# A change to a kernel

A Trainium2 kernel in raw Bass. Each change is traced through the code before it is run; then its result is given, and at the end why.

## The inputs

From the reference program:

~~~python
kernel_name = 'mk_seq_postln_d1_jaxref_r4_9dc92a'
_drawn_inputs = setup_inputs
def setup_inputs(seed: int=0):
    np.random.seed(seed)
    _w = jnp.asarray
    def _L0_attn_setup():
        import jax, jax.numpy as jnp
        import numpy as np
        D_MODEL = 256
        D_STATE = 64
        EXPAND = 2
        D_INNER = D_MODEL * EXPAND
        DT_RANK = 32
        B, L = (4, 1024)
        key = jax.random.key(seed)
        ks = jax.random.split(key, 8)
        s = lambda fan_in: 1.0 / np.sqrt(fan_in)
        return {'x': jax.random.normal(ks[0], (B, L, D_MODEL), dtype=jnp.float32), 'W_in': jax.random.uniform(ks[1], (2 * D_INNER, D_MODEL), minval=-s(D_MODEL), maxval=s(D_MODEL)), 'conv_w': jax.random.uniform(ks[2], (D_INNER, 1, 4), minval=-s(4), maxval=s(4)), 'conv_b': jax.random.uniform(ks[3], (D_INNER,), minval=-s(4), maxval=s(4)), 'W_x': jax.random.uniform(ks[4], (DT_RANK + 2 * D_STATE, D_INNER), minval=-s(D_INNER), maxval=s(D_INNER)), 'W_dt': jax.random.uniform(ks[5], (D_INNER, DT_RANK), minval=-s(DT_RANK), maxval=s(DT_RANK)), 'b_dt': jax.random.uniform(ks[6], (D_INNER,), minval=-s(DT_RANK), maxval=s(DT_RANK)), 'W_out': jax.random.uniform(ks[7], (D_MODEL, D_INNER), minval=-s(D_INNER), maxval=s(D_INNER))}
    _L0_attn_in = _L0_attn_setup()
    def _L0_ffn_setup():
        import jax, jax.numpy as jnp
        import numpy as np
        E = 16
        K = 4
        NG = 4
        TG = 2
        SCALE = 2.5
        NORM_TOPK = True
        H = 256
        I = 128
        SH_I = I * 2
        B, S = (2, 512)
        key = jax.random.key(seed)
        ks = jax.random.split(key, 9)
        def w(k, shape, fan_in):
            return jax.random.normal(k, shape, jnp.float32) * (1.0 / np.sqrt(fan_in))
        return {'hidden_states': jax.random.normal(ks[0], (B, S, H), jnp.float32), 'gate_w': w(ks[1], (E, H), H), 'gate_bias': jnp.zeros((E,), jnp.float32), 'Wg': w(ks[2], (E, I, H), H), 'Wu': w(ks[3], (E, I, H), H), 'Wd': w(ks[4], (E, H, I), I), 'Ws_g': w(ks[5], (SH_I, H), H), 'Ws_u': w(ks[6], (SH_I, H), H), 'Ws_d': w(ks[7], (H, SH_I), SH_I)}
    _L0_ffn_in = _L0_ffn_setup()
    _d = {'L0_attn_x': _L0_attn_in['x'], 'L0_attn_W_in': _L0_attn_in['W_in'], 'L0_attn_conv_w': _L0_attn_in['conv_w'], 'L0_attn_conv_b': _L0_attn_in['conv_b'], 'L0_attn_W_x': _L0_attn_in['W_x'], 'L0_attn_W_dt': _L0_attn_in['W_dt'], 'L0_attn_b_dt': _L0_attn_in['b_dt'], 'L0_attn_W_out': _L0_attn_in['W_out'], 'L0_ffn_gate_w': _L0_ffn_in['gate_w'], 'L0_ffn_gate_bias': _L0_ffn_in['gate_bias'], 'L0_ffn_Wg': _L0_ffn_in['Wg'], 'L0_ffn_Wu': _L0_ffn_in['Wu'], 'L0_ffn_Wd': _L0_ffn_in['Wd'], 'L0_ffn_Ws_g': _L0_ffn_in['Ws_g'], 'L0_ffn_Ws_u': _L0_ffn_in['Ws_u'], 'L0_ffn_Ws_d': _L0_ffn_in['Ws_d']}
    _x0 = _d['L0_attn_x']
    _d['L0_attn_x'] = jax.random.normal(jax.random.fold_in(jax.random.key(seed), 1), (2, 2048, 256), dtype=_x0.dtype)
    del _x0
    return _d
def setup_inputs(seed=0):
    import zlib
    import numpy as np
    out = dict(_drawn_inputs(seed))
    spreads = {'L0_ffn_gate_bias': (0.0, 0.1)}
    factors = {'L0_attn_W_x': 6.592, 'L0_attn_W_dt': 6.322, 'L0_attn_b_dt': 5.03}
    for name, (base, spread) in spreads.items():
        noise = np.random.default_rng([zlib.crc32(name.encode()), seed]).standard_normal(out[name].shape)
        drawn = base * np.exp(spread * noise) if base else spread * noise
        out[name] = jnp.asarray(drawn.astype(out[name].dtype))
    for name, factor in factors.items():
        out[name] = (out[name] * factor).astype(out[name].dtype)
    return out
~~~

## The kernel

This version passes the check below. Parts that the changes do not touch are left out, as marked.

~~~python
import concourse.bass as bass
from concourse import mybir
from contextlib import ExitStack
P = 128
F32 = mybir.dt.float32
F32R = mybir.dt.float32r
BF16 = mybir.dt.bfloat16
I32 = mybir.dt.int32
ALU = mybir.AluOpType
ACT = mybir.ActivationFunctionType
AX_X = mybir.AxisListType.X
EPS = 1e-5
# ... lines 13 to 18 left out
def mamba_moe(nc, x_tok, x_T, w_in_T, conv_w, conv_b, w_x_T, w_dt_T, b_dt, w_out_T,
# ... lines 20 to 24 left out
    E, _, I = wg_T.shape
    SH = ws_d_T.shape[0]
    T = 512
    NT = N // T
    SUB = T // P
    KD, KI, KS = D // P, DI // P, SH // P
# ... lines 31 to 38 left out
    EARLY = (HT * T * TOP - E * (P - 1)) // P // (SUB * RING) * SUB * RING
    NTILES = -(-(N * TOP + E * (P - 1)) // P // (SUB * RING)) * SUB * RING
    FIRST_DONE = -(-(HT * T * TOP + E * (P - 1)) // P // (SUB * RING)) * SUB * RING
    MOST_DONE = -(-((NT - 1) * T * TOP + E * (P - 1)) // P // (SUB * RING)) * SUB * RING
    LISTED = (EARLY, NTILES - EARLY)
# ... lines 44 to 48 left out
    gu_hi_buf = nc.dram_tensor("gu_hi_buf", (P, E * KD * 2 * I), F32).ap()
    d_hi_buf = nc.dram_tensor("d_hi_buf", (P, E * D), F32).ap()
    with ExitStack() as ctx:
# ... lines 52 to 55 left out
        psum = ctx.enter_context(nc.psum_tensor("psum", [P, 8, T], F32))
# ... lines 57 to 77 left out
        segs = slice(LEAD, LEAD + NSEG)
# ... lines 79 to 88 left out
        raw_gu = sb("raw_gu", [P, E, KD, 2 * I], F32, p0)
# ... lines 90 to 121 left out
        before = p1sb("before", [P, NG, NG])
# ... lines 123 to 152 left out
        ew_gu_lo = p2sb("ew_gu_lo", [P, E, KD, 2 * I], F32R)
        ew_d_lo = p2sb("ew_d_lo", [P, E, D], F32R)
        tiles_in = p2sb("tiles_in", [P, RING, SUB, ROW])
        ew_gu_hi = p2sb("ew_gu_hi", [P, E, KD, 2 * I], F32R)
        g_act = p2sb("g_act", [P, SUB, I])
# ... lines 158 to 161 left out
        e_act = p2sb("e_act", [P, SUB, I])
# ... lines 163 to 174 left out
        assert LATE_IN * TOP * D <= E * KD * 2 * I
# ... lines 176 to 178 left out
        names = """w_in_x0_in w_in_x1_in w_in_z0_in w_in_z1_in w_x_in w_dt_in w_out_in gate_in w_sgu_in w_sd_in consts_in bias_in
# ... lines 180 to 185 left out
            logit_mm logit_out gate_mm gate_sum gate_exp route_step sel_done rank_mm routed sent0 sent1 sent2
            sgu_mm ssilu h_done sd_mm res_done
            raw_in0 raw_in1 table_step table_mm table_done pad_at_done pad_ready pads_out w_high w_low w_stored gu_hi_in d_hi_in
            tile_in0 tile_in1 tile_in2 tile_in3 t_mm t_h t_l gu_mm g_silu e_mul at_mm a_h a_l y_mm
            y_evac y_id_done y_sent0_0 y_sent1_0 y_sent2_0 y_sent3_0 y_sent0_1 y_sent1_1 y_sent4_1 y_sent5_1
            y_in0 y_in1 y_in2 y_in3 y_in4 y_in5 y_in6 y_in7 y_in8 y_in9 y_in10 y_in11 y_in12 y_in13 y_in14 y_in15
            y_in16 y_in17 y_in18 y_in19 y_paired y_total
            y_used0 y_used1 y_used2 y_used3 y_paired_dve y_summed last_step cut_done
            o_bn o_agg o_norm o_ready o_done o_done_dve stored""".split()
        s = {n: sem(n) for n in names}
        def at_least_alone(eng, name, n):
            if isinstance(n, int):
                return at_least(eng, name, n)
            n = eng.to_reg(n)
            eng.wait_ge(s["ones_ready"], 1)
            eng.wait_ge(s[name], n)
        def at_least(eng, name, n):
            if isinstance(n, int) and n <= 0:
                return
            eng.wait_ge(s[name], n)
# ... lines 206 to 212 stand in the diff
            return RING * j + u, u % RING, j + u // RING, u % 2
        def table_values(eng, table, q, most):
            return nc.values_load_multi_w_load_instructions(
                table[0:1, bass.ds(SUB * q, SUB)], engines=(eng.engine,), min_val=0, max_val=most,
                skip_runtime_bounds_check_because="the table is clamped to these bounds")[1]
        def quads_done(tokens):
            return min(-(-(-(-(tokens * TOP + E * (P - 1)) // P)) // SUB), NQ)
        def is_first(j, u):
            return isinstance(j, int) and j == 0 and u == 0
        EQS, BQ = EARLY // SUB, MOST_DONE // SUB
        HQ, HB = FIRST_DONE // SUB, FIRST_DONE // SUB // RING
        NB = NTILES // SUB // RING
        HG = HT
        assert NB - HG >= HB and EARLY < FIRST_DONE
        def half_of(j, u):
            return int((j if isinstance(j, int) else j.min_val) * RING + u >= HQ)
# ... lines 229 to 235 stand in the diff
        BESIDE = SUB * HG
        LATE_BLOCKS = range(SUB * HG, SUB * 2 * HG)
        MOST_BLOCKS, LAST_BLOCKS = LATE_BLOCKS[:SUB * (HG - 1)], LATE_BLOCKS[SUB * (HG - 1):]
        DIRECT = MOST_BLOCKS[0:2]
        ON_DVE = LAST_BLOCKS[-1]
        PAIRED = [*MOST_BLOCKS[2:], *LAST_BLOCKS]
        NORMS = ((0, BESIDE), (SUB * HG, SUB * (HG + 2)), (SUB * (HG + 2), SUB * 2 * HG))
        assert max(b - a for a, b in NORMS) <= NORMED
        ACT_NORMED = SUB * (2 * HG - 1)
        STORED_AT = {3: ((0, 4),), 7: ((4, 8),), 11: ((8, 12),), 23: ((12, 16), (16, 20), (20, 24)),
                     27: ((26, 28),)}
        STORES = sum(map(len, STORED_AT.values())) + 3
        def out_slot(j, u):
            if u >= NQ - 2:
                return RING + u - (NQ - 2)
            return u % RING if half_of(j, u) == 0 else u % 2
        def y_left(eng, j, u):
            q, slot, turn, par = quad(j, u)
            if isinstance(q, int) and q < 0:
                return
# ... lines 256 to 259 left out
        def out_free(eng, j, u):
            if u >= NQ - 2:
                return
            y_left(eng, j, u - (RING if half_of(j, u) == 0 or half_of(j, u - 2) == 0 else 2))
        def results_sent(eng, h, end):
            for b in range((RING, 2)[h]):
                at_least(eng, f"y_sent{b}_{h}", 16 * SUB * (end // RING if h == 0 else (min(end, NQ - 2) - HQ) // 2))
            for q in range(NQ - 2, end):
                at_least(eng, f"y_sent{out_slot(0, q)}_{h}", 16 * SUB)
        def late_slot(b):
            return SUB + b - SUB * HG
        def sum_of(g, i):
            return psum[:, 2 * (g - HG) + i // 2, (i % 2) * D:(i % 2 + 1) * D]
        GU_COLS, D_COLS = KD * 2 * I, D
        GU_PIECES, PIECES = E * GU_COLS // WCOLS, (E * GU_COLS + E * D_COLS) // WCOLS
        def piece(i, gu, d):
            if i < GU_PIECES:
                n = WCOLS // GU_COLS
                return gu[:, i * n:(i + 1) * n, :, :].rearrange("p e k i -> p (e k i)")
            n, i = WCOLS // D_COLS, i - GU_PIECES
            return d[:, i * n:(i + 1) * n, :].rearrange("p e d -> p (e d)")
# ... lines 281 to 296 stand in the diff
        def x_bank(c):
            return c % 2
        DT_BANK = 2
        SPARE_BANK = 6
        WARM_TILES = 3
        def dt_bank(t, c):
            if c < 2:
                return 4 + c
            return c - 2 if t == NT - 1 else 4 + c if t == 0 else 2 + c
        def z_bank(c):
            return 2 + c % 2
        def win_half(i):
            return slice(i * DI // 2, (i + 1) * DI // 2)
        block = ctx.enter_context(nc.Block())
        taps = cw_taps
        @block.sync
        def _(sp_):
            def load_x(t):
                at_least(sp_, "x_hi_done", t)
                at_least(sp_, "x_lo_done", t)
# ... lines 317 to 345 left out
            for e in range(E):
                for i, w in enumerate((wg_T, wu_T)):
                    sp_.dma_start(raw_gu[:, e, :, i * I:(i + 1) * I],
# ... lines 349 to 381 left out
            at_least(sp_, "table_done", 2)
# ... lines 383 to 410 left out
            def load_tiles(j, u):
                q, slot, turn, _ = quad(j, u)
                if isinstance(q, int) and q == EQS:
                    at_least(sp_, "pads_out", 16 * (1 + E))
                    rows_sent(NT)
                    at_least(sp_, "table_done", 4)
# ... lines 417 to 423 left out
                if q - 1 == HQ + LAG:
                    results_sent(sp_, 0, HQ)
                for g, i in block_beside(q - 1):
# ... lines 427 to 437 left out
            for g, i in block_beside(NQ - 1):
                load_results(g, i, i, g + 1)
            results_sent(sp_, 1, BQ)
            at_least(sp_, "gu_mm", NQ)
# ... lines 442 to 452 left out
        def _(pool):
# ... lines 454 to 499 left out
            def send(t, blocks=range(SUB)):
                at_least_alone(pool, "routed", t + 1)
# ... lines 502 to 533 left out
            def send_results(j, u):
# ... lines 535 to 538 left out
                at_least_alone(pool, "y_evac", q + 1)
# ... lines 540 to 551 left out
        def _(pe):
# ... lines 553 to 564 left out
            def z_proj(t, c):
                if c == 0:
                    at_least(pe, "dt_lo", t)
                elif c == 1:
                    at_least(pe, "gate_sum", t - 1)
                    at_least(pe, "routed", t - 2)
# ... lines 571 to 618 left out
            def gate(t):
# ... lines 620 to 625 left out
                if t == NT - 1:
                    at_least(pe, "routed", t)
# ... lines 628 to 638 left out
            def shared_up(t, i):
                at_least(pe, "res_done", 2 * t)
                at_least(pe, "h_done", KS * t + i)
                for j in range(2):
                    c = slice(j * SH + i * P, j * SH + (i + 1) * P)
# ... lines 644 to 647 left out
            def ranks(t, logits_read):
                at_least(pe, "sel_done", t + 1)
                at_least(pe, "routed", t)
# ... lines 651 to 657 left out
                if t == NT - 1:
                    at = end
                    for b in range(CUTS[-1]):
                        n = sum(cut > b for cut in CUTS)
                        mm = pe.matmul(psum[:, 3, at + (len(CUTS) - n) * E:at + len(CUTS) * E]
# ... lines 663 to 665 left out
            def shared_down(t, blocks=range(SUB)):
                at_least(pe, "h_done", KS * (t + 1))
                for b in blocks:
                    o = psum[:, 6 + b // 2, (b % 2) * D:(b % 2 + 1) * D]
                    for c in range(KS):
                        mm = pe.matmul(o, sh[:, c, b * P:(b + 1) * P], wsd[:, c, :], start=c == 0, stop=c == KS - 1)
                    if b % 2:
                        mm.then_inc(s["sd_mm"], 1)
            def table_mm(h):
                at_least(pe, "table_step", sum(TABLE_STEPS[:h + 1]))
                if h == 0:
                    at_least(pe, "dt_lo", NT)
                for i, v in enumerate((tile_ef, tile_row)):
                    mm = pe.matmul(table_bank(h, i), v[:, :], ident[:, 0:LISTED[h]], start=True, stop=True)
                mm.then_inc(s["table_mm"], 1)
# ... lines 681 to 698 left out
            def tile(t):
                dt_out(t, range(0, 2))
                if t > 1:
                    shared_down(t - 2, range(2, SUB))
# ... lines 703 to 724 left out
                shared_down(t - 1, range(0, 2))
# ... lines 726 to 745 left out
            z_proj(0, 2)
            x_proj(0, 3)
            z_proj(0, 3)
            spin(7)
            pe.wait_ge(s["w_x_in"], 48)
            dt_in(0)
            pe.wait_ge(s["wdt_h"], 1)
            pe.wait_ge(s["wdt_l"], 1)
            pe.wait_ge(s["dt_ones"], 1)
            first_tile()
            pe.wait_ge(s["tri_ready"], 1)
            pe.wait_ge(s["ones_ready"], 1)
            pe.wait_ge(s["wsgu_h"], 1)
            pe.wait_ge(s["wsgu_l"], 1)
            pe.wait_ge(s["w_sd_in"], 16)
            for t in range(1, NT - 1):
                tile(t)
            def tile_experts(q):
                return table_values(pe, tile_e, q, E - 1)
            def turn_x(j, u, ks=range(KD)):
# ... lines 766 to 773 stand in the diff
                        at_least(pe, "halo_in", KI * NT)
                    for i in range(SUB):
                        mm = pe.transpose(x_turned(q, k)[:, i * P:(i + 1) * P],
                                          tiles_in[:, slot, i, k * P:(k + 1) * P], ident[:, :])
                    mm.then_inc(s["t_mm"], 1)
            def gate_up(j, u, experts):
                q, slot, turn, par = quad(j, u)
                if is_first(j, u):
# ... lines 782 to 792 stand in the diff
                        pe.matmul(o, t_hi[par][:, k, r], w_hi, start=k == 0, stop=False)
                        pe.matmul(o, t_hi[par][:, k, r], w_lo, start=False, stop=False)
                        mm = pe.matmul(o, t_lo[par][:, k, r], w_hi, start=False, stop=k == KD - 1)
                mm.then_inc(s["gu_mm"], 1)
            def turn_act(j, u):
                q, slot, turn, par = quad(j, u)
                at_least(pe, "e_mul", q + 1)
                at_least(pe, "a_l", q)
                for i in range(SUB):
                    mm = pe.transpose(psum[:, 4, i * P:(i + 1) * P], e_act[:, i, :], ident[:, :])
                mm.then_inc(s["at_mm"], 1)
            def down(j, u, experts):
                q, slot, turn, par = quad(j, u)
                if is_first(j, u):
                    at_least(pe, "d_hi_in", 32)
                    at_least(pe, "res_done", 2 * NT)
                at_least(pe, "a_l", q + 1)
                at_least(pe, "y_evac", q)
                for i, e in enumerate(experts):
                    o = psum[:, 6 + i // 2, (i % 2) * D:(i % 2 + 1) * D]
                    r = slice(i * P, (i + 1) * P)
                    w_hi, w_lo = (w[:, bass.ds(e, 1), :].squeeze(1) for w in (ew_d_hi, ew_d_lo))
                    pe.matmul(o, a_hi[:, r], w_hi, start=True, stop=False)
                    pe.matmul(o, a_hi[:, r], w_lo, start=False, stop=False)
                    mm = pe.matmul(o, a_lo[:, r], w_hi, start=False, stop=True)
# ... lines 818 to 852 stand in the diff
                    ranks(NT - 1, NT)
            t = NT - 1
            dt_out(t, range(KI))
            table_mm(0)
            at_least(pe, "logit_out", t)
            ranks(t - 2, t - 1)
            shared_down(t - 2, range(2, SUB))
            shared_up(t - 1, 0)
            at_least(pe, "routed", t - 1)
            gate_turn(t - 1)
            out_proj_by_pairs(t)
            at_least(pe, "table_done", 2)
            turn_x(0, 0)
            shared_up(t - 1, 1)
            transposes(t)
            shared_down(t - 1)
            ranks(t - 1, t)
            gate_up(0, 0, tile_experts(0))
            gate(t)
            turn_x(0, 1)
# ... lines 873 to 875 left out
            down(0, NQ - 1, tile_experts(NQ - 1))
            for b in LATE_BLOCKS[:-1]:
# ... lines 878 to 884 left out
                if b == LAST_BLOCKS[0]:
                    at_least(pe, "y_evac", NQ)
# ... lines 887 to 892 left out
        def _(act):
            A = nc.scalar.activation
            def split_x(t):
# ... lines 896 to 898 left out
                A(x_hi[:, :, :], xT[:, :, :], ACT.Copy).then_inc(s["x_hi_done"], 1)
            def conv_in(t, chunks):
                for c in chunks:
# ... lines 902 to 905 left out
                    A(xc[:, c, :], psum[:, x_bank(c), :], ACT.Identity, bias=cbias[:, c:c + 1],
                      scale=taps[:, c, HALO:HALO + 1]).then_inc(s["x_evac"], 1)
                    A(halo_x[:, c, :], psum[:, x_bank(c), T - HALO:T], ACT.Copy).then_inc(s["halo_in"], 1)
            def silu_z(t, chunks):
                for c in chunks:
                    at_least(act, "z_mm", KI * t + c + 1)
                    at_least(act, "m_done", KI * (t - 1) + c + 1)
                    A(zs[:, c, :], psum[:, z_bank(c), :], ACT.Silu).then_inc(s["z_evac"], 1)
            def silu_xc(t, chunks):
                for c in chunks:
                    at_least(act, "halo_added", PAIRS * t + c // 2 + 1)
                    A(xc[:, c, :], xc[:, c, :], ACT.Silu).then_inc(s["xc_done"], 1)
            def dt_high(t):
                at_least(act, "wx_mm", t + 1)
                at_least(act, "wdt_mm", KI * t)
                A(dt[0:3 * R, :], psum[0:3 * R, DT_BANK, :], ACT.Copy).then_inc(s["dt_hi"], 1)
            def abs_part(t, chunks):
                for c in chunks:
                    at_least(act, "wdt_mm", KI * t + c + 1)
                    at_least(act, "y_done", PAIRS * t)
                    A(sp[:, c, :], psum[:, dt_bank(t, c), :], ACT.Abs).then_inc(s["abs_done"], 1)
            def log_part(t, chunks):
                for c in chunks:
                    at_least(act, "abs_done", KI * t + c + 1)
                    A(sp[:, c, :], sp[:, c, :], ACT.Exp, scale=-1.0).then_inc(s["exp_done"], 1)
                for c in chunks:
                    at_least(act, "exp_done", KI * t + c + 1)
                    A(sp[:, c, :], sp[:, c, :], ACT.Ln, bias=1.0).then_inc(s["ln_done"], 1)
            def normalize(t):
# ... lines 935 to 937 left out
                for b in range(SUB):
                    A(row[t % ROWS][:, b, 0:D], xtok[:, b, :], ACT.Identity, bias=shift[:, b:b + 1],
                      scale=rstd[:, b:b + 1]).then_inc(s["x1_done"], 1)
            def x1T_high(t):
                at_least(act, "sgu_mm", KS * t)
                at_least(act, "logit_mm", t)
                for k in range(KD):
                    at_least(act, "xt_mm", KD * t + k + 1)
                    A(x1T_hi[:, k, :], psum[:, 4 + k, :], ACT.Copy).then_inc(s["x1T_h"], 1)
            def gate_out(t):
                at_least(act, "logit_mm", t + 1)
                A(logits[:, :], psum[0:2 * E, 3, :], ACT.Copy).then_inc(s["logit_out"], 1)
            def gate_exp(t):
                at_least(act, "gate_sum", t + 1)
                A(score[:, :, :], score[:, :, :], ACT.Exp, scale=-1.0).then_inc(s["gate_exp"], 1)
            def shared_silu(t, i):
                at_least(act, "sgu_mm", KS * t + i + 1)
                A(sg[:, i, :], psum[:, 6, :], ACT.Silu).then_inc(s["ssilu"], 1)
            def shared_weights_high():
                act.wait_ge(s["w_sgu_in"], 32)
                A(wsgu_hi[:, :, :], wsgu_f, ACT.Copy).then_inc(s["wsgu_h"], 1)
            def weights_high(i):
# ... lines 960 to 965 left out
                A(w_hi_now[:, :], piece(i, raw_gu, raw_d), ACT.Copy).then_inc(s["w_high"], 1)
# ... lines 967 to 981 left out
            def tile(t, more=True):
                gate_out(t - 1)
# ... lines 984 to 988 left out
                gate_exp(t - 1)
# ... lines 990 to 992 left out
                shared_silu(t - 1, 0)
# ... lines 994 to 999 left out
                shared_silu(t - 1, 1)
# ... lines 1001 to 1018 left out
            for i in range(2):
                for name, c in ((f"w_in_x{i}_in", win_half(i)), (f"w_in_z{i}_in", win_half(2 + i))):
                    act.wait_ge(s[name], 16)
                    A(win_hi[:, :, c], win_f[:, :, c], ACT.Copy).then_inc(s["win_h"], 1)
# ... lines 1023 to 1029 left out
            A(wdt[:, :], wdt_f, ACT.Copy).then_inc(s["wdt_h"], 1)
            silu_xc(0, range(0, 2))
            conv_in(0, range(3, KI))
            silu_z(0, range(3, KI))
            split_x(1)
            silu_xc(0, range(2, KI))
            dt_high(0)
            act.wait_ge(s["gate_in"], 16)
            A(gw_hi, gw[:, :, :], ACT.Copy).then_inc(s["gw_h"], 1)
            act.wait_ge(s["win_l"], 4)
            act.wait_ge(s["wdt_l"], 1)
            nc.scalar.preload_act_table_set("natural_log_exp_and_others")
            first_tile()
            act.wait_ge(s["wsgu_l"], 1)
            for t in range(1, NT - 1):
                tile(t, t < NT - 2)
            def x_high(j, u, k):
                q, slot, turn, par = quad(j, u)
                at_least(act, "t_mm", KD * q + k + 1)
                at_least(act, "gu_mm", q - 1)
                A(t_hi[par][:, k, :], x_turned(q, k), ACT.Copy).then_inc(s["t_h"], 1)
            def gate_silu(j, u):
# ... lines 1052 to 1058 stand in the diff
                at_least(act, "at_mm", q + 1)
                at_least(act, "y_mm", q)
                A(a_hi[:, :], psum[:, 4, :], ACT.Copy).then_inc(s["a_h"], 1)
            def result(j, u):
                q, slot, turn, par = quad(j, u)
                at_least(act, "y_mm", q + 1)
                out_free(act, j, u)
                at_least(act, "y_id_done", 2 * SUB * (q + 1))
                for i in range(SUB):
                    ins = A(y_out[out_slot(j, u)][:, i, :], psum[:, 6 + i // 2, (i % 2) * D:(i % 2 + 1) * D], ACT.Copy,
                            scale=y_w[:, q % IDS, i:i + 1])
                ins.then_inc(s["y_evac"], 1)
            def result_rows(j, u):
                q, slot, turn, par = quad(j, u)
                y_left(act, j, u - IDS)
                for i, e in enumerate(table_values(act, tile_e, q, E - 1)):
                    A(y_ids[:, q % IDS, i:i + 1], tiles_in[:, slot, i, bass.ds(D + E + e, 1)], ACT.Copy) \
                     .then_inc(s["y_id_done"], 1)
                    A(y_w[:, q % IDS, i:i + 1], tiles_in[:, slot, i, bass.ds(D + e, 1)], ACT.Copy) \
                     .then_inc(s["y_id_done"], 1)
            def store(first, end):
                at_least(act, "o_done", end)
                act.dma_start(out.rearrange("(n p) d -> p n d", p=P)[:, first:end, :],
                              res[:, first:end, :]).then_inc(s["stored"], 16)
            def out_norm(k):
                first, end = NORMS[k]
                at_least(act, "o_ready", k + 1)
                for b in range(first, min(end, ACT_NORMED)):
                    g, i = b // SUB, b % SUB
                    A(res[:, b, :], sum_of(g, i) if g >= HG else res[:, b, :], ACT.Identity,
                      bias=o_shift[k % 2][:, b - first:b - first + 1],
                      scale=o_rstd[k % 2][:, b - first:b - first + 1]).then_inc(s["o_done"], 1)
                    if b == NORMS[1][1] - 1:
                        for late in LAST_BLOCKS:
                            at_least(act, f"y_in{late_slot(late)}", 16)
                    for a, z in STORED_AT.get(b, ()):
# ... lines 1095 to 1134 stand in the diff
            log_part(t, range(0, 2))
            abs_part(t, range(2, KI))
            log_part(t, range(2, KI))
            gate_exp(t - 1)
            shared_silu(t - 1, 0)
            at_least(act, "wout_mm", 2 * NT)
            at_least(act, "w_stored", 16 * PIECES)
            at_least(act, "w_low", PIECES)
            for k in range(KD):
                x_high(0, 0, k)
            shared_silu(t - 1, 1)
# ... lines 1146 to 1153 stand in the diff
        @block.vector
        def _(dve):
            V = nc.vector
            def f32(ap):
                return ap.bitcast(F32)
            def inverse_root(v, half_bits, y, z, h, name, n):
                def then(ins):
                    nonlocal n
                    n = n + 1
                    ins.then_inc(s[name], 1)
                    dve.wait_ge(s[name], n)
                then(V.tensor_scalar(half_bits, v.bitcast(I32), 1, None, ALU.arith_shift_right))
                then(V.tensor_scalar(y.bitcast(I32), half_bits, -1.0, RSQRT_MAGIC, ALU.mult, ALU.add))
                then(V.scalar_tensor_tensor(z, v, -0.5, y, ALU.mult, ALU.mult))
                then(V.tensor_tensor(h, z, y, ALU.mult))
                V.scalar_tensor_tensor(z, h, 1.5, z, ALU.add, ALU.mult).then_inc(s[name], 1)
                n = n + 1
                then(V.scalar_tensor_tensor(y, h, 1.5, y, ALU.add, ALU.mult))
                then(V.tensor_tensor(h, z, y, ALU.mult))
                then(V.tensor_scalar(z, h, 1.5, 2.5, ALU.mult, ALU.add))
# ... lines 1174 to 1186 left out
            def conv_halo(t, i):
                at_least(dve, "conv_step", HALO * (KI * t + 2 * i + 2))
                at_least(dve, "halo_done", t + 1)
                c = slice(2 * i, 2 * i + 2)
# ... lines 1191 to 1196 left out
            def softplus(t, i):
                c = slice(2 * i, 2 * i + 2)
# ... lines 1199 to 1242 left out
            def shared_act(t, i):
                at_least(dve, "ssilu", KS * t + i + 1)
                at_least(dve, "sd_mm", 2 * t)
                V.tensor_tensor(sh[:, i, :], sg[:, i, :], psum[:, 7, :], ALU.mult).then_inc(s["h_done"], 1)
            def residual(t):
                at_least(dve, "x1_done", SUB * (t + 1))
                for h in range(2):
                    at_least(dve, "sd_mm", 2 * t + h + 1)
                    V.scalar_tensor_tensor(res[:, bass.ds(t * SUB + 2 * h, 2), :], row[t % ROWS][:, 2 * h:2 * h + 2, 0:D], 2.0,
                                           psum[:, 6 + h, :].rearrange("p (b d) -> p b d", d=D),
                                           ALU.mult, ALU.add).then_inc(s["res_done"], 1)
# ... lines 1254 to 1262 left out
            def gate_logits(t):
                dve.wait_ge(s["gate_mm"], t + 1)
                V.tensor_reduce(score[:, :, :], psum[:, 3, 0:2 * SUB * E].rearrange("p (b i e) -> p b e i", i=2, e=E),
                                axis=AX_X, op=ALU.add).then_inc(s["gate_sum"], 1)
            def route(t):
                done[0] = 0
                dve.wait_ge(s["gate_exp"], t + 1)
# ... lines 1270 to 1321 left out
            def place(t):
# ... lines 1323 to 1328 left out
                if t == NT - 1:
                    at = (3 * SUB + 1) * E
                    V.tensor_tensor(cut_counts[:, :, :], before_t.to_broadcast([P, len(CUTS), E]),
                                    psum[:, 3, at:at + len(CUTS) * E].rearrange("p (b e) -> p b e", e=E), ALU.add) \
# ... lines 1333 to 1337 left out
                V.tensor_scalar(row_id[t % ROWS][:, :, :], pos8[:, :, 0:TOP], 1.0, None, ALU.subtract).then_inc(s["routed"], 1)
# ... lines 1339 to 1359 left out
            def second_sizes():
                V.tensor_copy(pad_at[:, :], counts[0:1, NT, :]).then_inc(s["pad_at_done"], 1)
                at_least(dve, "table_mm", 1)
# ... lines 1363 to 1373 left out
                first = slice(LEAD, LEAD + E)
# ... lines 1375 to 1402 left out
            def table_out(h):
                at_least(dve, "table_mm", h + 1)
                for i, v in enumerate((tile_e, tile_at)):
                    first = sum(LISTED[:h])
                    V.tensor_copy(v[:, first:first + LISTED[h]], table_bank(h, i)).then_inc(s["table_done"], 1)
# ... lines 1408 to 1427 left out
            def tile(t, more=True):
                softplus(t, 0)
                if t > 1:
                    residual(t - 2)
                gate_logits(t - 1)
# ... lines 1433 to 1440 left out
                shared_act(t - 1, 0)
# ... lines 1442 to 1454 left out
                shared_act(t - 1, 1)
# ... lines 1456 to 1492 left out
            low, bias = slice(2 * R, 3 * R), slice(3 * R, KDT)
            V.tensor_tensor(wdt_f[bias, :], wdt_f[bias, :], f32(wdt[bias, :]), ALU.subtract).then_inc(s["wdt_step"], 1)
            V.tensor_scalar(wdt[bias, :], f32(wdt[bias, :]), ident[bias, 3 * R:3 * R + 1], None, ALU.mult) \
             .then_inc(s["wdt_step"], 1)
            dve.wait_ge(s["wdt_step"], 2)
            V.scalar_tensor_tensor(wdt[bias, :], wdt_f[bias, :], ident[bias, 3 * R + 1:3 * R + 2], f32(wdt[bias, :]),
                                   ALU.mult, ALU.add).then_inc(s["wdt_step"], 1)
            dve.wait_ge(s["wdt_step"], 3)
            V.tensor_tensor(wdt[low, :], wdt_f[low, :], f32(wdt[low, :]), ALU.subtract).then_inc(s["wdt_l"], 1)
            dt_low(0)
            dve.wait_ge(s["gw_h"], 1)
            V.tensor_tensor(gw_lo, gw[:, :, :], f32(gw_hi), ALU.subtract).then_inc(s["gw_l"], 1)
            dve.wait_ge(s["before_ready"], 1)
            dve.wait_ge(s["const_ready"], 3)
            dve.wait_ge(s["bias_in"], 16)
            dve.wait_ge(s["pre_zero"], 4)
            first_tile()
            for t in range(1, NT - 1):
                tile(t, t < NT - 2)
            def turned_low(j, u, k):
                q, slot, turn, par = quad(j, u)
                at_least(dve, "t_h", KD * q + k + 1)
                V.tensor_tensor(t_lo[par][:, k, :], x_turned(q, k), f32(t_hi[par][:, k, :]), ALU.subtract) \
# ... lines 1516 to 1522 stand in the diff
            def act_low(j, u):
                q, slot, turn, par = quad(j, u)
                at_least(dve, "a_h", q + 1)
                V.tensor_tensor(a_lo[:, :], psum[:, 4, :], f32(a_hi[:, :]), ALU.subtract).then_inc(s["a_l"], 1)
            def block_sum(g, i, u, n):
                x2 = res[:, bass.ds(SUB * g + i, 1), :].squeeze(1)
                y = y_in[u]
                at_least(dve, f"y_in{u}", 16 * n)
                V.tensor_tensor(y[:, 0:2, :], y[:, 0:2, :], y[:, 2:4, :], ALU.add).then_inc(s["y_paired_dve"], 1)
                at_least(dve, "y_paired_dve", SUB * g + i + 1)
                V.tensor_tensor(y[:, 0, :], y[:, 0, :], y[:, 1, :], ALU.add).then_inc(s["y_summed"], 1)
                at_least(dve, "y_summed", SUB * g + i + 1)
                V.tensor_tensor(x2, x2, y[:, 0, :], ALU.add).then_inc(s[f"y_used{u}"], 1)
                at_least_alone(dve, f"y_used{u}", n)
                b = SUB * g + i
                V.bn_stats(o_stats[:, b, :], x2).then_inc(s["o_bn"], 1)
            def aggregate(k, blocks):
                first = NORMS[k][0]
                for b in blocks:
                    at_least(dve, "o_bn", b + 1)
# ... lines 1543 to 1549 left out
                dve.wait_ge(s["o_norm"], steps + 1)
                if k >= 2:
                    at_least(dve, "o_done", NORMS[k - 2][1])
                rstd, shift = o_rstd[k % 2][:, 0:n], o_shift[k % 2][:, 0:n]
                inverse_root(o_var[:, 0:n], o_half_bits[:, 0:n], rstd, o_root_z[:, 0:n], o_root_h[:, 0:n],
                             "o_norm", steps + 1)
                V.scalar_tensor_tensor(shift, o_mv[:, 0:n, 0], -1.0, rstd, ALU.mult, ALU.mult) \
                 .then_inc(s["o_ready"], 1)
            def late(q):
                if q == LATE_GATE:
                    route(NT - 1)
                if q == LATE_GATE + 1:
                    pick(NT - 1)
                if q == LATE_GATE + 2:
                    choose(NT - 1)
                if q == LATE_RANKS:
                    place(NT - 1)
                if q == LATE_TABLE - 2:
                    second_sizes()
                if q == LATE_TABLE - 1:
# ... lines 1570 to 1604 stand in the diff
            place(t - 2)
            softplus(t, 0)
            gate_logits(t - 1)
            softplus(t, 1)
            for i in PIECES_OF[TABLE_TILE - 1]:
                weights_low(i)
            route(t - 1)
            shared_act(t - 1, 0)
            pick(t - 1)
            norm_in(t, range(0, 2))
            layer_norm(t)
            shared_act(t - 1, 1)
            at_least(dve, "w_stored", 16 * PIECES)
            for k in range(KD):
                turned_low(0, 0, k)
            choose(t - 1)
            x1T_low(t)
            place(t - 1)
            residual(t - 1)
            each_quad(iteration)
# ... lines 1625 to 1710 left out
~~~

## The check

Each version is built for the chip and then run in the instruction-level simulator with its race detector on. The run must end, and the outputs must be finite and agree with the reference within bounds. A version can fail by a data race, a semaphore race, a deadlock, NaN or inf, wrong values, a read of memory that it has not written, or a refusal by the build. The simulator fills memory that was never written with NaN and refuses most reads of bytes that still belong to an earlier tile.

## Change 1, to the kernel above

~~~diff
--- before.py
+++ after.py
@@ -206,7 +206,7 @@
         TABLE_STEPS = (10, 35)
         def table_bank(h, i):
             at = (3 * SUB + 1) * E + i * LISTED[h]
-            return psum[0:1, (2, 4)[h], at:at + LISTED[h]]
+            return psum[0:1, (2, 3)[h], at:at + LISTED[h]]
         NORM_STEPS = 11
         NQ = NTILES // SUB
         def quad(j, u):
@@ -229,7 +229,7 @@
         def each_quad(iteration):
             for q in range(NQ):
                 iteration(0, q)
-        LAG = 5
+        LAG = 4
         def block_beside(q):
             n = q - HQ - LAG
             return [(b // SUB, b % SUB) for b in range(BESIDE) if b * (NQ - HQ - LAG) // BESIDE == n]
@@ -281,16 +281,13 @@
         RAW_FIRST = E // 2
         PIECES_OF = [(0, 1, 2, 3), (4, 5, 6, 7), (8,), (9,), (10,), (11,)] + [()] * (NT - 6)
         assert sum(map(len, PIECES_OF)) == PIECES
-        def up_bank(q):
-            return 0 if q <= DEEP or (q - DEEP) % 2 == 0 else 2
+        UP = slice(0, 2)
         def x_turned(q, k):
-            if q >= DEEP + 2:
-                return psum[:, 5, :]
             return psum[:, 2 if k == 0 else 1 if q == 0 else 5, :]
         TABLE_TILE = HT + 2
         GU_FREE, D_FREE = (5, 13), 8
         LATE_GATE, LATE_RANKS, LATE_SENDS, LATE_TABLE = 0, 3, 3, 6
-        DEEP = 5
+        SETTLED = 5
         PADS_AT = (9, 10, 11, 11)
         HALO_STEPS = 5
         PAIRS = KI // 2
@@ -766,8 +763,6 @@
                 q, slot, turn, par = quad(j, u)
                 at_least(pe, f"tile_in{slot}", 16 * SUB * (turn + 1))
                 for k in ks:
-                    if q >= DEEP + 2:
-                        at_least(pe, "t_l", KD * q + k)
                     at_least(pe, "t_l", KD * (q - 1) + k + 1)
                     if is_first(j, u):
                         at_least(pe, "conv_step", HALO * KI * NT)
@@ -782,11 +777,9 @@
                     at_least(pe, "gu_hi_in", 48)
                     at_least(pe, "w_low", PIECES)
                 at_least(pe, "t_l", KD * (q + 1))
-                at_least(pe, "e_mul", q if q <= DEEP else q - 1)
-                if q == DEEP + 1:
-                    at_least(pe, "routed", NT)
+                at_least(pe, "e_mul", q)
                 for i, e in enumerate(experts):
-                    o = psum[:, up_bank(q) + i // 2, (i % 2) * 2 * I:(i % 2 + 1) * 2 * I]
+                    o = psum[:, UP.start + i // 2, (i % 2) * 2 * I:(i % 2 + 1) * 2 * I]
                     r = slice(i * P, (i + 1) * P)
                     for k in range(KD):
                         w_hi, w_lo = (w[:, bass.ds(e, 1), k, :].squeeze(1) for w in (ew_gu_hi, ew_gu_lo))
@@ -818,35 +811,18 @@
                 mm.then_inc(s["y_mm"], 1)
             def iteration(j, u):
                 q = u
-                if q < DEEP:
+                if q + 2 < NQ:
                     turn_x(j, u + 2)
-                    if q == 1:
-                        shared_down(NT - 1)
-                    if q >= 1:
-                        down(j, u - 1, tile_experts(q - 1))
-                    experts = tile_experts(q + 1)
-                    turn_act(j, u)
+                if q == 1:
+                    shared_down(NT - 1)
+                if q >= 1:
+                    down(j, u - 1, tile_experts(q - 1))
+                experts = tile_experts(q + 1) if q + 1 < NQ else None
+                turn_act(j, u)
+                if q == LATE_TABLE:
+                    table_mm(1)
+                if q + 1 < NQ:
                     gate_up(j, u + 1, experts)
-                else:
-                    if q + 2 < NQ:
-                        turn_x(j, u + 2, range(0, 1))
-                    if q + 1 < NQ:
-                        gate_up(j, u + 1, tile_experts(q + 1))
-                    if q == LATE_TABLE:
-                        at_least(pe, "a_l", q)
-                        table_mm(1)
-                    experts = tile_experts(q - 1)
-                    if q + 1 == NQ:
-                        turn_act(j, u)
-                    at_least(pe, "a_l", q)
-                    at_least(pe, "y_evac", q - 1)
-                    if q + 2 < NQ:
-                        turn_x(j, u + 2, range(1, KD))
-                    down(j, u - 1, experts)
-                    if q == LATE_TABLE:
-                        at_least(pe, "table_done", 4)
-                    if q + 1 < NQ:
-                        turn_act(j, u)
                 if q == 0:
                     shared_up(NT - 1, 1)
                 if q == LATE_RANKS:
@@ -1052,7 +1028,7 @@
                 q, slot, turn, par = quad(j, u)
                 at_least(act, "gu_mm", q + 1)
                 at_least(act, "e_mul", q)
-                A(g_act[:, :, :], psum[:, up_bank(q):up_bank(q) + 2, :].rearrange("p a (b i) -> p (a b) i", i=2 * I)[:, :, 0:I],
+                A(g_act[:, :, :], psum[:, UP, :].rearrange("p a (b i) -> p (a b) i", i=2 * I)[:, :, 0:I],
                   ACT.Silu).then_inc(s["g_silu"], 1)
             def act_high(j, u):
                 q, slot, turn, par = quad(j, u)
@@ -1095,40 +1071,28 @@
                         store(a, z)
             def iteration(j, u):
                 q = u
-                if q < DEEP:
-                    gate_silu(j, u)
-                    if q == 0:
-                        gate_out(NT - 1)
-                        for k in range(KD):
-                            x_high(j, u + 1, k)
-                        shared_silu(NT - 1, 0)
+                gate_silu(j, u)
+                if q == 0:
+                    gate_out(NT - 1)
+                    for k in range(KD):
+                        x_high(j, u + 1, k)
+                    shared_silu(NT - 1, 0)
+                if q + 2 < NQ:
                     for k in range(KD):
                         x_high(j, u + 2, k)
+                if q < SETTLED:
                     if q >= 1:
                         result(j, u - 1)
                     act_high(j, u)
                     result_rows(j, u)
-                    if q == 0:
-                        shared_silu(NT - 1, 1)
-                    if q == LATE_GATE:
-                        gate_exp(NT - 1)
                 else:
-                    if q == DEEP:
-                        gate_silu(j, u)
-                    else:
-                        act_high(j, u - 1)
-                    if q + 2 < NQ:
-                        x_high(j, u + 2, 0)
-                    if q > DEEP:
-                        result(j, u - 2)
-                    if q == DEEP:
-                        result_rows(j, u)
-                    if q + 1 < NQ:
-                        result_rows(j, u + 1)
-                    if q + 1 < NQ:
-                        gate_silu(j, u + 1)
-                    if q + 2 < NQ:
-                        x_high(j, u + 2, 1)
+                    result_rows(j, u)
+                    act_high(j, u)
+                    result(j, u - 1)
+                if q == 0:
+                    shared_silu(NT - 1, 1)
+                if q == LATE_GATE:
+                    gate_exp(NT - 1)
             t = NT - 1
             gate_out(t - 1)
             abs_part(t, range(0, 2))
@@ -1146,8 +1110,6 @@
             normalize(t)
             x1T_high(t)
             each_quad(iteration)
-            act_high(0, NQ - 1)
-            result(0, NQ - 2)
             result(0, NQ - 1)
             for k in range(len(NORMS)):
                 out_norm(k)
@@ -1516,7 +1478,7 @@
                  .then_inc(s["t_l"], 1)
             def weigh(j, u):
                 q, slot, turn, par = quad(j, u)
-                up = psum[:, up_bank(q):up_bank(q) + 2, :].rearrange("p a (b i) -> p (a b) i", i=2 * I)
+                up = psum[:, UP, :].rearrange("p a (b i) -> p (a b) i", i=2 * I)
                 at_least(dve, "g_silu", q + 1)
                 at_least(dve, "at_mm", q)
                 V.tensor_tensor(e_act[:, :, :], g_act[:, :, :], up[:, :, I:2 * I], ALU.mult).then_inc(s["e_mul"], 1)
@@ -1570,35 +1532,28 @@
                     second_rows()
                 if q == LATE_TABLE:
                     table_out(1)
-                for g, i in block_beside(q):
+            def sums(q, part):
+                for g, i in block_beside(q)[part]:
                     block_sum(g, i, i, g + 1)
             def iteration(j, u):
                 q = u
                 weigh(j, u)
-                if q < DEEP:
-                    if q == 0:
-                        for k in range(KD):
-                            turned_low(j, u + 1, k)
-                        gate_logits(NT - 1)
-                        shared_act(NT - 1, 0)
-                    if q == 1:
-                        residual(NT - 1)
+                if q == 0:
+                    for k in range(KD):
+                        turned_low(j, u + 1, k)
+                    gate_logits(NT - 1)
+                    shared_act(NT - 1, 0)
+                if q == 1:
+                    residual(NT - 1)
+                if q + 2 < NQ:
                     for k in range(KD):
                         turned_low(j, u + 2, k)
-                    act_low(j, u)
-                    if q == 0:
-                        shared_act(NT - 1, 1)
-                    late(q)
-                else:
-                    if q > DEEP:
-                        act_low(j, u - 1)
-                    if q + 1 == NQ:
-                        act_low(j, u)
-                    if q + 2 < NQ:
-                        turned_low(j, u + 2, 0)
-                    late(q)
-                    if q + 2 < NQ:
-                        turned_low(j, u + 2, 1)
+                sums(q, slice(1, None))
+                act_low(j, u)
+                if q == 0:
+                    shared_act(NT - 1, 1)
+                late(q)
+                sums(q, slice(0, 1))
             t = NT - 1
             table_out(0)
             residual(t - 2)
~~~

### Trace

**Step 1. The hunks in order.**
- `table_bank`: half 1 moves from PSUM bank 4 to bank 3.
- `LAG` 5 to 4: alters `block_beside`, and the trip where SP calls `results_sent(sp_, 0, HQ)`.
- `up_bank` is replaced by `UP`, banks 0 and 1. `x_turned` always uses bank 2 (k=0) and bank 5 (k=1). `DEEP` goes and `SETTLED = 5` comes.
- `turn_x`: an extra `t_l` wait goes.
- `gate_up`: always waits `e_mul >= q`; the `routed` wait goes.
- PE `iteration`: one order for all q; `table_mm(1)` sits after `turn_act(6)`; the waits on `a_l`, `y_evac` and `table_done` 4 go.
- ACT: `gate_silu` reads `UP`. Its `iteration` has one order, with `result_rows` first from q=5. The tail keeps only `result(0, NQ - 1)`.
- DVE: `weigh` reads `UP`. The block sums leave `late` and become `sums(q, part)`, with part `slice(1, None)` before `act_low` and part `slice(0, 1)` after `late`.

**Step 2. Constants.** N=4096, T=512, NT=8, SUB=4, E=16, TOP=4. The names `tile_in0..3` give RING=4. NORMS, `STORED_AT` and `y_in0..19` fit HT=HG=4. EARLY = (8192-2032)//128 = 48, a multiple of 16. NTILES = 144, so NQ=36. FIRST_DONE = 80, so HQ=20. EQS=12, BESIDE=16, LISTED=(48, 96).

**Step 3. Table half 1 in bank 3.** `at` is 13*16 = 208, and the two pieces cover columns 208 to 399, inside 512. Could this overwrite cut counts at column 208 that are still needed? `place(NT-1)` reads them in `late(3)`. `table_mm(1)` waits `at_least(pe, "table_step", sum(TABLE_STEPS[:h + 1]))`, 45, whose later steps come from DVE trips 4 and 5, after `place`. The gate logits were consumed at trip 0. `UP` now stays in banks 0 and 1, so nothing printed in the quad loop shares bank 3. Each matmul is a complete start-and-stop group, so the zero-region rule of the Trainium skill's PSUM page harms nothing.

**Step 4. Removed PE wait on `table_done` 4.** Does PE read the second half of `tile_e` unordered? The first such read is `tile_experts(12)` in trip 11. In trip 10, `turn_x(j, 12)` waits on `tile_in0`, whose load SP issues after `at_least(sp_, "table_done", 4)`. That chain orders the read. ACT's `result_rows(12)` follows `x_high(12)`, which waits on `t_mm` from the same turn.

**Step 5. PSUM reuse in the loop.** Trip 10: `turn_x(12)` waits `t_l >= KD*11+k+1`, so DVE has finished with tile 11 in that bank, and ACT's read precedes DVE's through `t_h`. `gate_up(11)` waits `e_mul >= 11`, so `weigh(10)` has read banks 0 and 1, and ACT's `gate_silu(10)` precedes that weigh through `g_silu`. `turn_act(10)` waits `a_l >= 10` before rewriting bank 4. `down(9)` waits `y_evac >= 9` for banks 6 and 7. All of these hold.

**Step 6. Engine order at a middle trip.** PE trip 10: turn 12, down 9, turn_act 10, gate_up 11. `down(9)` needs `result(8)`, which ACT issues in trip 9. `act_high(10)` needs `at_mm` 11 and `y_mm` 10; PE issues `down(9)` before `turn_act(10)`. `result(9)` needs `y_id_done` 80, produced by `result_rows` up to 9. `x_high(12)` needs `gu_mm` 11, already waited on by `gate_silu(10)`. There is no cycle. The last trip, 35, has no turn or gate_up; `act_high(35)` runs, then `result(34)`, and the tail runs `result(35)` after PE's `down(0, NQ - 1, ...)`.

**Step 7. Table step and DVE.** PE's `table_mm(1)` at trip 6 follows `e_mul >= 7`, which DVE issues after `late(5)`. DVE's `table_out(1)` in `late(6)` needs only that matmul. Does the route through `act_low(6)` block? It needs `at_mm` 7, before `table_mm(1)` on PE. No circle there.

**Step 8. `block_beside` with LAG 4.** NQ-HQ-LAG = 12. Blocks with `b * 12 // 16 == n`: n=0 gives 0 and 1; n=1 gives 2; n=2 gives 3; n=3 gives 4 and 5; n=11 gives 15. So trip 24 has [(0,0), (0,1)] and trip 35 has [(3,3)]. On SP, `q - 1 == HQ + LAG` means load 25, which waits for results of quads below 20. ACT makes `result(19)` in trip 20, and that does not need tile 25. The slot for block (1,0), loaded beside tile 28, is freed by DVE trip 24, which needs tiles only to 26. The loads can proceed.

**Step 9. Order of the sums.** Does `block_sum` tolerate being called out of block order? Its lines are `V.tensor_tensor(y[:, 0:2, :], ...).then_inc(s["y_paired_dve"], 1)` and then `at_least(dve, "y_paired_dve", SUB * g + i + 1)`. The semaphore counts calls, while the threshold is the block number plus one. They agree only if blocks are summed as 0, 1, 2 and so on.

Trips 0 to 23 call nothing, since n is negative, so `y_paired_dve` is 0 at trip 24. `sums(24, slice(1, None))` picks (0,1) first. `y_in1 >= 16` is met by its load. The pairing add raises `y_paired_dve` to 1. The next wait is for 0+1+1 = 2. The missing increment belongs to block (0,0), which `sums(24, slice(0, 1))` calls later on the same DVE queue, after `act_low` and `late`.

Might another engine supply it? Every printed increment of `y_paired_dve` is in `block_sum`, a DVE function; the name list has a separate `y_paired`. DVE sums in left-out lines lie after the quad loop on this same queue and cannot run first. DVE therefore stands still in trip 24.

**Step 10. Spread of the stop.** `act_low(24)` never runs, so `a_l` stays at 24. PE's `down(24)` waits `a_l >= 25` in trip 25 and stops. ACT then stops in turn, at `gate_silu(25)` or `act_high(25)` for lack of `e_mul` or `at_mm`. Pool and SP wait on their results. `y_summed` and `o_bn` carry the same in-order assumption but are not reached.

**Step 11. Weighing.** The bank move, the single `UP` pair and the dropped `table_done` wait all close. The reversed pair of sums meets a threshold that only a later instruction of the same queue can satisfy, on every schedule. No data race was found among the printed accesses before trip 24. The forecast is a hang at the first `block_sum` of trip 24.

Verdict before the run: it deadlocks (chance of passing: 3 in 100).

### Result

The version deadlocked.

~~~text
DeadlockException: Deadlock detected!
simulate(): machine quiescent with 13 timeline(s) still parked — deadlock:
  Core 0: DVE waits for an instruction of its own.
  Core 0: DVE is stuck at I-16046 (TensorTensor, kernel.py:1495): y_paired_dve (Sem245) is 1 and must be >= 2. DVE I-16054 (TensorTensor, kernel.py:1493) would add 1, but comes 4 instructions after this wait, on the same engine; 14 more instructions would add to it.
  Core 0: PL is stuck at I-2482 (EventSemaphore, just before kernel.py:539): y_evac (Sem209) is 24 and must be >= 25. ACT I-13311 (Activation, kernel.py:1044) would add 1, but comes 6 instructions after I-13303, where ACT is stuck; 11 more instructions would add to it.
  Core 0: SP is stuck at I-1213 (DMA
~~~

## Trying a fix

Step 9 found this: DVE's `y_paired_dve` is 1 and must be 2, and its own later I-16054 would add the missing 1. A repair has to supply block order within a trip; exchanging the two slices also restores `y_summed` and `o_bn`. The message is cut at SP.

~~~diff
--- before.py
+++ after.py
@@ -1549,10 +1549,10 @@
                     for k in range(KD):
                         turned_low(j, u + 2, k)
-                sums(q, slice(1, None))
+                sums(q, slice(0, 1))
                 act_low(j, u)
                 if q == 0:
                     shared_act(NT - 1, 1)
                 late(q)
-                sums(q, slice(0, 1))
+                sums(q, slice(1, None))
             t = NT - 1
             table_out(0)
~~~

Blocks now run 0 to 15 in order, so each block's threshold equals the calls made; the sums stay split around `act_low`. The first sum now precedes `act_low(24)`, but its load follows only tile 25's load and results below quad 20, none of which needs `act_low(24)`. No new buffer or count appears. The remaining risk is a fault after trip 24, in the left-out tail or the bank 3 accesses, that the hang hid. Chance of passing: 88 in 100.

The patched version passed the check.

The run confirms that block order was the fault and that the check finds no second one behind it; the patched version was not run on a chip. Block order is not the only repair, as the text before the run has it: thresholds that count the calls made would also end the hang. The accesses that the bank move changed, `table_mm(1)` and `table_out(1)`, belong to trip 6, so they did not lie behind the hang. The body of `load_results` is left out, so the statement of what the load of block (0,0) follows was not fully read from the code. It cures the fault and keeps the split and the rest of the change. In a trip with a single block it gives up a placement: `slice(0, 1)` takes that block, so its sum now precedes `act_low` instead of following `late`. The bank move and `LAG` were not tested alone.

## Why change 1 failed

The rule comes from `block_sum`: its semaphores count calls while its thresholds are block numbers, so blocks must be summed in ascending order. In the passing kernel, `for g, i in block_beside(q)` inside `late` walked the list in that order.

A chip would hang too, since the Trainium skill's PSUM page makes the VectorE queue strict FIFO; not run.

The trace in hindsight. The forecast was right, and Step 9 decided it. Step 3 is false in "nothing printed in the quad loop shares bank 3": `gate_logits(NT - 1)` reads `psum[:, 3, ...]` in trip 0, and `ranks(NT - 1, NT)` in trip 3 writes it. The order argument before those words still stands. Step 1 is false in "`x_turned` always uses bank 2 (k=0) and bank 5 (k=1)": its line still reads `1 if q == 0 else 5`, so k=1 of quad 0 uses bank 1, which the change leaves as it was. Step 10 is false in naming `gate_silu(25)` as a possible stop "for lack of `e_mul`": `weigh(24)` has raised `e_mul` to 25 and `gate_up(25)` was issued, so that call passes; `act_high(25)`, lacking `at_mm` 26, is likely where ACT parks. The patched version leaves the bank move, `LAG` and the dropped waits in place, so the simulator accepts them. Step 9 placed DVE sums in left-out lines after the quad loop without seeing them. The message's count settles the point: 1 increment made, 1 named and 14 more are the 16 calls for blocks 0 to 15, so no left-out line adds to `y_paired_dve`.

To carry over. When a change splits or reorders calls whose wait threshold is computed from an index while the semaphore counts calls, check, within each trip that has more than one item and from one trip to the next, that the calls still run in ascending index order on that queue, or that the thresholds follow the new order.
